# A change to a kernel

A Trainium2 kernel in Tile. Each change is traced through the code before it is run; then its result is given, and at the end why.

## The inputs

The reference program's inputs, by name, type and shape:

~~~text
x: float32 [8, 512, 256]
ctx_1024: float32 [8, 64, 256]
mask_BxSxS2_ik1: int32 [8, 512, 64]
L0_attn_W_q: float32 [256, 256]
L0_attn_W_k: float32 [256, 256]
L0_attn_W_v: float32 [256, 256]
L0_attn_W_o: float32 [256, 256]
L0_attn_W_down_kv: float32 [256, 64]
L0_attn_W_up_k: float32 [64, 256]
L0_attn_W_up_v: float32 [64, 256]
L0_ffn_W_exp: float32 [256, 1024]
L0_ffn_b_exp: float32 [1024]
L0_ffn_up_weights: float32 [10, 512, 2, 2]
L0_ffn_up_bias: float32 [1024]
L0_ffn_down_weights: float32 [10, 512, 2, 2]
L0_ffn_W_con: float32 [1024, 256]
L0_ffn_b_con: float32 [256]
L0_ffn_down_bias: float32 [256]
L1_attn_wq: float32 [1024, 256]
L1_attn_w_kv_down: float32 [128, 256]
L1_attn_w_k_up: float32 [1024, 128]
L1_attn_w_v_up: float32 [1024, 128]
L1_attn_wo: float32 [256, 1024]
L1_xattn_Wq1: float32 [256, 512]
L1_xattn_Wk1: float32 [256, 512]
L1_xattn_Wv1: float32 [256, 512]
L1_xattn_Wk2: float32 [256, 512]
L1_xattn_Wv2: float32 [256, 512]
L1_xattn_Wo: float32 [512, 256]
L1_xattn_bo: float32 [256]
L1_ffn_gamma: float32 [256]
L1_ffn_beta: float32 [256]
L1_ffn_router_w: float32 [8, 256]
L1_ffn_W1: float32 [8, 256, 1024]
L1_ffn_W2: float32 [8, 1024, 256]
~~~

## The kernel

This version passes the check below. Parts that the changes do not touch are left out, as marked.

~~~python
from contextlib import ExitStack, contextmanager
from functools import partial
import numpy as np
import concourse.bass as bass
import concourse.tile as tile
from concourse import mybir
from concourse._compat import with_exitstack
from concourse.masks import make_identity
F32 = mybir.dt.float32
I32 = mybir.dt.int32
AF = mybir.ActivationFunctionType
ALU = mybir.AluOpType
AX = mybir.AxisListType
PSUM = bass.MemoryType.PSUM
P = 128
S = 512
D = 256
S2 = 64
NT = S // P
KC = D // P
NEG = -1.0e30
LN_EPS = 1e-5
SLOT = 2048
BLK = 256
def _pipeline(units, stages, later=None):
    units = list(units)
    for step in range(len(units) + len(stages) - 1):
        for k, stage in enumerate(stages):
            if 0 <= step - k < len(units):
                stage(*units[step - k])
        if later:
            later.pop(0)()
    while later:
        later.pop(0)()
@with_exitstack
def decoder_kernel(ctx: ExitStack, tc: tile.TileContext, a: dict, out: bass.AP):
    nc = tc.nc
    NB = a["x"].shape[0]
    NE = a["mo_w1"].shape[0]
    REGION = NB * S
    NBLK = 2 * REGION // BLK + NE - 1
    pe, act, dve, pool, sp = nc.tensor, nc.scalar, nc.vector, nc.gpsimd, nc.sync
    const = ctx.enter_context(tc.tile_pool(name="const", bufs=1))
    ring = ctx.enter_context(tc.tile_pool(name="ring", bufs=8))
    work = ctx.enter_context(tc.tile_pool(name="work", bufs=2))
    pp = {}
    @contextmanager
    def psum(name, s, t, o):
        with (
            tc.tile_pool(name=f"ps_s{name}", bufs=s, space=PSUM) as pp["s"],
            tc.tile_pool(name=f"ps_t{name}", bufs=t, space=PSUM) as pp["t"],
            tc.tile_pool(name=f"ps_o{name}", bufs=o, space=PSUM) as pp["o"],
        ):
            yield
    def phase(name):
        return tc.tile_pool(name=name, bufs=2, side="right", reuse_waits="tile")
    def slot(name):
        return ring.tile([P, SLOT], F32, tag="slot", name=name)
    def s_tile(name):
        return pp["s"].tile([P, 2, 512], F32, tag="s", name=name)
    def t_tile(name):
        return pp["t"].tile([P, 4, P], F32, tag="t", name=name)
    def o_tile(name):
        return pp["o"].tile([P, 512], F32, tag="o", name=name)
    n_evac = [0]
    def evac(dst, src):
        n_evac[0] += 1
        if n_evac[0] % 2:
            dve.tensor_copy(dst, src)
        else:
            act.copy(dst, src)
    ident = const.tile([P, P], F32, name="ident")
    make_identity(nc, ident)
    mhalf = const.tile([P, NT], F32, name="mhalf")
    pool.memset(mhalf, -0.5)
    one = const.tile([1, 1], F32, name="one")
    pool.memset(one, 1.0)
    row16 = const.tile([P, 4], F32, name="row16")
    pool.memset(row16, 0.0)
    pool.affine_select(
        out=row16, in_=row16, compare_op=ALU.not_equal, fill=1.0, base=-16, pattern=[[-32, 4]], channel_multiplier=1
    )
    aug = const.tile([P, 1], F32, name="aug")
    dve.tensor_reduce(aug, row16, AX.X, ALU.add)
    noaug = const.tile([P, 1], F32, name="noaug")
    dve.tensor_scalar(noaug, aug, -1.0, 1.0, ALU.mult, ALU.add)
    xs = [const.tile([P, NT, D], F32, name=f"x{b}") for b in range(NB)]
    def load_x(b):
        sp.dma_start(out=xs[b], in_=a["x"][b].rearrange("(i p) d -> p i d", p=P))
    load_x(0)
    def rows(w):
        return w.rearrange("(c p) n -> p c n", p=P)
# ... lines 93 to 102 left out
    wo0 = const.tile([P, KC, D], F32, name="wo0")
    decay = slot("decay").rearrange("p (i n) -> p i n", i=NT)
    sp.dma_start(out=wkT, in_=rows(a["l0_wkT"]))
    sp.dma_start(out=wvT, in_=rows(a["l0_wvT"]))
    sp.dma_start(out=wdown, in_=rows(a["l0_wdown"]))
    sp.dma_start(out=wq0, in_=rows(a["l0_wq"]))
    sp.dma_start(out=wupk, in_=a["l0_wupk"])
    sp.dma_start(out=wupv, in_=a["l0_wupv"])
    sp.dma_start(out=fall, in_=a["decay"][0].partition_broadcast(P))
    sp.dma_start(out=rise, in_=a["decay"][S - 1].partition_broadcast(P))
    dve.tensor_scalar(rise, rise, float(np.exp(0.01 * (S - 1))), None, ALU.mult)
    for t in (fall, rise):
        dve.tensor_scalar(t, t, noaug, aug, ALU.mult, ALU.add)
    sp.dma_start(out=decay, in_=a["decay"].rearrange("(i p) n -> p i n", p=P))
    sp.dma_start(out=wo0, in_=rows(a["l0_wo"]))
    for b in range(1, NB):
        load_x(b)
    wup = slot("wup").rearrange("p (c n) -> p c n", c=KC)
    wdnT = slot("wdnT").rearrange("p (c n) -> p c n", c=KC)
    sp.dma_start(out=wup, in_=rows(a["ff_wexp"]))
    sp.dma_start(out=wdnT, in_=rows(a["ff_wconT"]))
    upb = const.tile([P, 8], F32, name="upb")
    sp.dma_start(out=upb, in_=a["ff_upb"].rearrange("(c p) -> p c", p=P))
    dnb = const.tile([P, D], F32, name="dnb")
    dnb2 = work.tile([P, D], F32, tag="r", name="dnb2", bufs=1)
    sp.dma_start(out=dnb, in_=a["ff_bcon"].partition_broadcast(P))
    sp.dma_start(out=dnb2, in_=a["ff_dbias"].partition_broadcast(P))
    pool.tensor_tensor(dnb, dnb, dnb2, ALU.add)
    bo1 = const.tile([P, D], F32, name="bo1")
    sp.dma_start(out=bo1, in_=a["xa_bo"].partition_broadcast(P))
    ctxT = const.tile([P, KC, NB * S2], F32, name="ctxT")
    sp.dma_start(out=ctxT, in_=rows(a["ctxT"]))
    small = const.tile([P, 16], F32, name="small")
    sp.dma_start(out=small, in_=a["small"])
    hmask, rev = small[:, 0:8], small[:, 8:16]
    def transposed(dst, src, width=D):
        for c in range(width // P):
            t = t_tile("tT")
            for i in range(NT):
                pe.transpose(t[:, i, :], src[:, i, c * P : (c + 1) * P], ident)
            evac(dst[:, c, :], t.rearrange("p i n -> p (i n)"))
    def x_transposed(b):
        xT = work.tile([P, KC, S], F32, tag="xT", name="xT")
        transposed(xT, xs[b])
        return xT
    def normed(dst, r):
        st = work.tile([P, NT, 6], F32, tag="st", name="st")
        mv = work.tile([P, NT, 2], F32, tag="mv", name="mv")
        ve = work.tile([P, NT], F32, tag="ve", name="ve")
        rs = work.tile([P, NT], F32, tag="rs", name="rs")
        for i in range(NT):
            dve.bn_stats(st[:, i, :], r[:, i, :])
            dve.bn_aggr(mv[:, i, :], st[:, i, :])
        dve.tensor_scalar(ve, mv[:, :, 1], LN_EPS, None, ALU.add)
        pool.tensor_tensor(rs, ve, mhalf, ALU.pow)
        for i in range(NT):
            dve.tensor_scalar(
                dst[:, i, :], r[:, i, :], mv[:, i, 0:1], rs[:, i : i + 1], ALU.subtract, ALU.mult
            )
    def r_tile():
        return work.tile([P, NT, D], F32, tag="r", name="r", bufs=1)
    def project_and_norm(b, lhs, w, n, plus, later=None):
        r = r_tile()
        def piece(i2):
# ... lines 167 to 178 left out
            if i2 == NT // 2 - 1:
                normed(xs[b], r)
        for i2 in range(NT // 2):
            if later is None:
                piece(i2)
            else:
                later.append(partial(piece, i2))
    def p_tile(n=S, bufs=3):
        return ph.tile([P, 2, n], F32, tag="p", name="p", bufs=bufs)
    def pt_tile():
        return ph.tile([P, 2, NT, P], F32, tag="pt", name="pt")
    def col(name, n):
        return work.tile([P, n], F32, tag=name, name=name, bufs=4)
    def masked_softmax(s, p, m, n, scale, add_or_mult, sums, at):
        mx = col("mx", 2)
        nm = col("nm", 2)
# ... lines 195 to 212 left out
    def probs_transposed(p, pt, n):
        for j in range(2):
            t = t_tile("tP")
            for k in range(n):
                pe.transpose(t[:, k, :], p[:, j, k * P : (k + 1) * P], ident)
            evac(pt[:, j, 0:n, :], t[:, 0:n, :])
    def butterfly_ops(bfly, bias_row, ahead=4):
        def coef(name, k, at, rows_):
            w = bfly.tile([P, 512], F32, tag="coef", name="coef", bufs=ahead + 1)
            sp.dma_start(out=w[0:rows_], in_=a[name][k, at].partition_broadcast(rows_))
            return w
        def stage(name, k, ys, cross):
# ... lines 225 to 227 left out
            for y, rows_, n in ys:
                v = y.rearrange("p c (k two s) -> p c k two s", two=2, s=stride)
                va, vb = v[:, :, :, 0, :], v[:, :, :, 1, :]
                def temp(name):
                    t = bfly.tile([P, KC * 512], F32, tag=name, name=name, bufs=1)
                    return t[0:rows_, 0 : n * 512].rearrange("p (c k s) -> p c k s", c=n, s=stride)
                def scaled_by(dst, src, w, rows_=rows_, n=n):
                    w = w[0:rows_].rearrange("p (k s) -> p k s", s=stride).unsqueeze(1)
                    pool.tensor_tensor(dst, src, w.to_broadcast([rows_, n, nb, stride]), ALU.mult)
# ... lines 237 to 243 left out
        def stages():
            row = bias_row.unsqueeze(1)
            for k in range(10):
                yield from stage("ff_upw", k, ((wup, P, KC), (row, 1, 1)), (1, 2))
            for k in reversed(range(10)):
                yield from stage("ff_dnw", k, ((wdnT, P, KC),), (2, 1))
        waiting = []
        for fetch, run in stages():
            waiting.append((fetch and fetch(), run))
            if sum(w is not None for w, _ in waiting) == ahead:
                while True:
                    w, run = waiting.pop(0)
                    run(*([] if w is None else [w]))
                    yield
# ... lines 258 to 262 left out
    live = {}
    def qk_tiles():
        q = ph.tile([P, S], F32, tag="q", name="q")
        k = ph.tile([P, S], F32, tag="k", name="k")
        return q, k
    def l0_prepare(b):
        def turn(c):
            if c == 0:
                live["xT", b] = work.tile([P, KC, S], F32, tag="xT", name="xT")
            t = t_tile("tT")
            for i in range(NT):
                pe.transpose(t[:, i, :], xs[b][:, i, c * P : (c + 1) * P], ident)
            act.copy(live["xT", b][:, c, :], t.rearrange("p i n -> p (i n)"))
        def latent():
            xT = live["xT", b]
            latT = work.tile([P, S], F32, tag="lat", name="lat")
            o = t_tile("o_lat").rearrange("p i n -> p (i n)")
            for k in range(KC):
                pe.matmul(o[0:64, :], lhsT=wlat[:, k, :], rhs=xT[:, k, :], start=(k == 0), stop=(k == KC - 1))
            act.copy(latT[0:64, :], o[0:64, :])
            live["lat", b] = latT
        def values():
# ... lines 285 to 299 left out
            live["att", b] = work.tile([P, NT, D], F32, tag="att", name="att")
        return [partial(turn, 0), partial(turn, 1), latent, values]
    def l0_project(b, g):
        xT, latT = live["xT", b], live["lat", b]
        q, k = qk_tiles()
        s = s_tile("s_qk")
        for c in range(KC):
            pe.matmul(s[:, 0, :], lhsT=wq0[:, c, g * P : (g + 1) * P], rhs=xT[:, c, :], start=(c == 0), stop=(c == KC - 1))
        pe.matmul(s[:, 1, :], lhsT=wupk[:, g * P : (g + 1) * P], rhs=latT[0:64, :], start=True, stop=True)
        act.copy(q, s[:, 0, :])
        act.activation(k, s[:, 1, :], AF.Identity, bias=aug)
        live["qk", b, g] = q, k
        live["mx", b, g] = col("mx", 16).rearrange("p (i j) -> p i j", i=NT)
        live["diag", b, g] = diags[g % 2]
# ... lines 314 to 341 left out
    def l0_shift(b, g):
# ... lines 343 to 350 left out
        for name, x, tab in (("kr", k, rise), ("kf", k, fall), ("qf", q, fall), ("qr", q, rise)):
            t = ph.tile([P, S], F32, tag=name, name=name)
# ... lines 353 to 355 left out
    def l0_probs(b, g, kt):
# ... lines 357 to 370 left out
        for s in s2:
            pt = ph.tile([P, 2, S], F32, tag="pt", name="pt", bufs=3)
# ... lines 373 to 375 left out
    def l0_values(b, g, kt):
# ... lines 377 to 389 left out
        if kt == NT - 1:
            oT = ph.tile([P, S], F32, tag="oT", name="oT", bufs=1)
# ... lines 392 to 395 left out
        oT, att = live.pop(("oT", b, g)), live["att", b]
# ... lines 397 to 408 left out
    def l0_output(b):
        aT = ph.tile([P, KC, S], F32, tag="aT", name="aT", bufs=1)
        r = r_tile()
        def turn(c):
            t = t_tile("tT")
            for i in range(NT):
                pe.transpose(t[:, i, :], live["att", b][:, i, c * P : (c + 1) * P], ident)
            act.copy(aT[:, c, :], t.rearrange("p i n -> p (i n)"))
        def product(i2):
            o = t_tile("o_out").rearrange("p (j i) n -> p j (i n)", j=2)
            for j in range(2):
                i = 2 * i2 + j
                for c in range(KC):
                    pe.matmul(
                        o[:, j, :], lhsT=aT[:, c, i * P : (i + 1) * P], rhs=wo0[:, c, :], start=(c == 0), stop=(c == KC - 1)
                    )
            dve.tensor_tensor(r[:, 2 * i2 : 2 * i2 + 2, :], o, xs[b][:, 2 * i2 : 2 * i2 + 2, :], ALU.add)
            if i2 == 1:
                normed(xs[b], r)
        return [partial(turn, 0), partial(turn, 1), partial(product, 0), partial(product, 1)]
    with tc.tile_pool(name="bfly", bufs=1, side="right") as bfly, phase("l0_self") as ph, psum("a", 3, 1, 1):
        vaug = [ph.tile([P, NT, 288], F32, name=f"vaug{n}", bufs=1) for n in range(2)]
        mneg = ph.tile([P, NT, P], F32, name="mneg", bufs=1)
# ... lines 432 to 448 left out
        bias_row = bfly.tile([1, 1024], F32, name="bias_row")
        sp.dma_start(out=bias_row, in_=a["ff_bexp"].rearrange("(o n) -> o n", o=1))
# ... lines 451 to 490 left out
        l0_finish(*units[-1])
        later.extend(l0_output(NB - 1))
        for piece in later:
            piece()
# ... lines 495 to 499 left out
        dve.tensor_tensor(upb, o[:, 0:8], upb, ALU.add)
    ctx.enter_context(psum("b", 2, 2, 2))
    wqT = slot("wqT").rearrange("p (c n) -> p c n", c=KC)
    wqTp = slot("wqTp").rearrange("p (c n) -> p c n", c=KC)
# ... lines 504 to 512 left out
    sp.dma_start(out=wqT, in_=rows(a["at_wqT"]))
    sp.dma_start(out=wkdT, in_=rows(a["at_wkdT"]))
    sp.dma_start(out=wkuT, in_=a["at_wkuT"])
    sp.dma_start(out=wvuT, in_=a["at_wvuT"])
    sp.dma_start(out=cs, in_=a["rope"].rearrange("t p n -> p t n"))
    sp.dma_start(out=causal, in_=a["causal"])
    sp.dma_start(out=woT1, in_=rows(a["at_woT"]))
    def l0x_pre(b, i):
# ... lines 521 to 523 left out
        bd = work.tile([P, KC, 8, S2], F32, tag="att", name="bd")
        for c in range(KC):
            pool.tensor_tensor(
                bd[:, c],
                ctxT[:, c, b * S2 : (b + 1) * S2].unsqueeze(1).to_broadcast([P, 8, S2]),
                hmask.unsqueeze(2).to_broadcast([P, 8, S2]),
                ALU.mult,
            )
        mi = ph.tile([P, NT, S2], I32, tag="mi", name="mi")
        sp.dma_start(out=mi, in_=a["mask"][b].rearrange("(i p) k -> p i k", p=P))
        bias = ph.tile([P, NT, S2], F32, tag="bias", name="bias")
        dve.tensor_scalar(bias, mi, 1.0, 1.0e9, ALU.subtract, ALU.mult)
        v2 = ph.tile([P, 8, 32], F32, tag="v2", name="v2")
        pool.memset(v2, 0.0)
        for j in range(2):
            sp.dma_start(
                out=v2[64 * j : 64 * (j + 1), :, 16 * j : 16 * (j + 1)],
                in_=a["ctx"][b * S2 : (b + 1) * S2, :].rearrange("k (h two n) -> k h two n", two=2, n=16)[:, :, j, :],
            )
        live["xT", b], live["bd", b], live["bias", b], live["v2", b] = xT, bd, bias, v2
    def l0x_scores(b, i):
# ... lines 545 to 556 left out
        dve.scalar_tensor_tensor(
            p,
            s.rearrange("p c (h k) -> p (c h) k", k=S2),
            0.25,
            bias[:, i, :].unsqueeze(1).to_broadcast([P, 16, S2]),
            ALU.mult,
            ALU.add,
        )
        dve.tensor_reduce(mx, p, AX.X, ALU.max)
        dve.tensor_tensor(p, p, mx.unsqueeze(2).to_broadcast([P, 16, S2]), ALU.subtract)
        act.activation(p, p, AF.Exp)
        dve.tensor_reduce(sums, p, AX.X, ALU.add)
        live["p", b, i] = p, sums
    def l0x_transposes(b, i):
        p, sums = live.pop(("p", b, i))
        pf = p.rearrange("p h k -> p (h k)")
        pt = pt_tile().rearrange("p j k n -> p (j k) n")
        for c in range(2):
            t = t_tile("tP")
            for h in range(4):
                pe.transpose(t[:, h, :], pf[:, (4 * c + h) * P : (4 * c + h + 1) * P], ident)
            evac(pt[:, 4 * c : 4 * c + 4, :], t)
        live["pt", b, i] = pt, sums
    def l0x_values(b, i):
        pt, sums = live.pop(("pt", b, i))
        v2 = live["v2", b]
        o = o_tile("o_xpv")
# ... lines 584 to 590 left out
        dve.tensor_tensor(
            r[:, i, :].rearrange("p (h n) -> p h n", h=16),
            o[:, 0:D].rearrange("p (h n) -> p h n", h=16),
            rsum.unsqueeze(2).to_broadcast([P, 16, 16]),
            ALU.mult,
        )
        pool.tensor_tensor(r[:, i, :], r[:, i, :], xs[b][:, i, :], ALU.add)
        if i == NT - 1:
            normed(xs[b], r)
    with phase("l0_context") as ph:
        _pipeline(
            [(b, i) for b in range(NB) for i in range(NT)], [l0x_pre, l0x_scores, l0x_transposes, l0x_values]
        )
    def half_swapped(dst, src):
        d = dst.rearrange("p (h two n) -> p h two n", two=2, n=32)
        s = src.rearrange("p (h two n) -> p h two n", two=2, n=32)
        for j in range(2):
            pool.tensor_copy(d[:, :, j, :], s[:, :, 1 - j, :])
    for c in range(KC):
        half_swapped(wqTp[:, c, :], wqT[:, c, :])
    half_swapped(wkuTp, wkuT)
    def big_tile(name, bufs=1):
        return ph.tile([P, 8, S], F32, tag="big", name=name, bufs=bufs)
    def ffn_up(b):
# ... lines 615 to 631 left out
        xb = work.tile([P, NT, D], F32, tag="att", name="xb")
        pool.tensor_tensor(xb, xs[b], dnb.unsqueeze(1).to_broadcast([P, NT, D]), ALU.add)
        live["g", b] = g, xb
    def ffn_down(b):
        g, xb = live.pop(("g", b))
        project_and_norm(b, g, wdn, 8, xb)
    with phase("l0_ffn") as ph:
        wdn = ph.tile([P, 8, D], F32, tag="wdn", name="wdn", bufs=1)
        for f in range(0, 8, 2):
# ... lines 641 to 643 left out
            evac(wdn[:, f : f + 2, :].rearrange("p f n -> p (f n)"), t.rearrange("p j n -> p (j n)"))
        _pipeline([(b,) for b in range(NB)], [ffn_up, ffn_down])
    dram = ctx.enter_context(tc.tile_pool(name="dram", bufs=1, space=bass.MemoryType.DRAM))
    rows_in = dram.tile([NE * REGION, D], F32, name="rows_in")
    rows_out = dram.tile([NBLK * BLK, D], F32, name="rows_out")
    zero = work.tile([P, NT, D], F32, tag="att", name="zero")
    pool.memset(zero, 0.0)
    fills = rows_in.rearrange("(n r p) d -> n p r d", p=P, r=2 * NT)
    for n in range(NE * REGION // (2 * NT * P)):
        for j in range(2):
            sp.dma_start(out=fills[n, :, j * NT : (j + 1) * NT, :], in_=zero)
    def roped(dst, s):
        ab = ph.tile([P, 2, S], F32, tag="rope", name="rope")
        dve.tensor_tensor(ab, s, cs, ALU.mult)
        pool.tensor_tensor(dst, ab[:, 0, :], ab[:, 1, :], ALU.add)
    def l1_pre(b, c, i):
        if i:
            return
        if c == 0:
            xT = x_transposed(b)
            latT = work.tile([P, S], F32, tag="lat", name="lat")
# ... lines 665 to 669 left out
        xT, latT = live["xT", b], live["lat", b]
        cols = slice(c * P, (c + 1) * P)
        q, k = qk_tiles()
        s = s_tile("s_q")
# ... lines 674 to 684 left out
        v = ph.tile([P, NT, P], F32, tag="vc", name="vc")
        act.copy(v, t)
        live["qkv", b, c] = q, k, v
    def scaled(p, sums, n):
        rsum = col("rsum", 4)
        dve.reciprocal(rsum[:, 0:2], sums[:, 0:2])
        for j in range(2):
            dve.tensor_scalar(p[:, j, 0:n], p[:, j, 0:n], rsum[:, j : j + 1], None, ALU.mult)
    put_off = []
    def nothing(*_):
        pass
    def l1_scores(b, c, i):
# ... lines 697 to 705 left out
        sums = col("sums", 4)
        masked_softmax(s, p, causal[:, S - n : S], n, 1.0 / 8.0, (ALU.add, ALU.max), sums, 0)
        scaled(p, sums, n)
        live["p", b, c, i] = p
    def l1_transposes(b, c, i):
        pt = pt_tile()
        probs_transposed(live.pop(("p", b, c, i)), pt, i + 1)
        live["pt", b, c, i] = pt
    def out_tile(b, c, i):
        if i == 0:
            live["o", b, c] = o_tile("o_pv")
        return live["o", b, c][:, i * P : (i + 1) * P]
    def out_done(b, c, w, n, plus, then=None):
        if c == 0:
            live["aT", b] = big_tile("aT")
        aT = live["aT", b]
        evac(aT[:, c, :], live.pop(("o", b, c)))
        if c == n - 1:
            project_and_norm(b, aT, w, n, plus(), put_off)
            if then:
                then(b)
    def l1_values(b, c, i):
        pt = live.pop(("pt", b, c, i))
        _, _, v = live["qkv", b, c]
        o = out_tile(b, c, i)
# ... lines 731 to 739 left out
        if i == NT - 1:
            out_done(b, c, woT1, 8, lambda: xs[b])
    with phase("l1_self") as ph:
        _pipeline(
            [(b, c, i) for b in range(NB) for c in range(8) for i in range(NT)],
            [l1_pre, l1_scores, nothing, l1_transposes, l1_values],
            put_off,
# ... lines 747 to 756 left out
    for dst, name in ((wk2, "xa_wk2"), (wv2, "xa_wv2"), (wq1, "xa_wq1"), (wk1, "xa_wk1"), (wv1, "xa_wv1"), (wo1, "xa_wo")):
        sp.dma_start(out=dst, in_=rows(a[name]))
    NC2 = NB * S2
    k2 = slot("k2").rearrange("p (c n) -> p c n", c=4)
    for c in range(4):
# ... lines 762 to 771 left out
    def l1x_pre(b, c, i):
        if i:
            return
        if c == 0:
# ... lines 776 to 781 left out
            vx = work.tile([P, S], F32, tag="lat", name="vx")
            evac(vx[0:S2, :], o[0:S2, :])
            live["xT", b], live["vx", b] = xT, vx
        xT = live["xT", b]
        cols = slice(c * P, (c + 1) * P)
        q, k = qk_tiles()
        s = s_tile("s_qk")
# ... lines 789 to 803 left out
        v = ph.tile([P, NT, P], F32, tag="vc", name="vc")
        act.copy(v, t)
        live["qkv", b, c] = q, k, v
    def l1x_scores(b, c, i):
# ... lines 808 to 811 left out
        for j in range(2):
# ... lines 813 to 816 left out
            pe.matmul(s[:, S : S + S2], lhsT=lhsT, rhs=k2[h : h + 64, c, b * S2 : (b + 1) * S2], start=True, stop=True)
            dve.tensor_reduce(nm[:, j : j + 1], s[:, 0 : S + S2], AX.X, ALU.max, negate=True)
            act.activation(
                p[:, j, :], s[:, 0 : S + S2], AF.Exp, bias=nm[:, j : j + 1], accum_out=sums[:, j : j + 1]
# ... lines 821 to 823 left out
    def l1x_transposes(b, c, i):
        p = live.pop(("p", b, c, i))
        pt = pt_tile()
        probs_transposed(p, pt, NT)
        t = t_tile("tP2")
        for j in range(2):
            pe.transpose(t[0:S2, j, :], p[:, j, S : S + S2], ident)
        pt2 = ph.tile([P, 2, P], F32, tag="pt2", name="pt2")
        evac(pt2[0:S2], t[0:S2, 0:2, :])
        live["pt", b, c, i] = pt, pt2
    def l1x_values(b, c, i):
        pt, pt2 = live.pop(("pt", b, c, i))
        _, _, v = live["qkv", b, c]
        vx = live["vx", b]
# ... lines 838 to 850 left out
        def plus():
            xb = work.tile([P, NT, D], F32, tag="att", name="xb")
            pool.tensor_tensor(xb, xs[b], bo1.unsqueeze(1).to_broadcast([P, NT, D]), ALU.add)
            return xb
        if i == NT - 1:
            out_done(b, c, wo1, 4, plus, routed)
    keep = ctx.enter_context(tc.tile_pool(name="routing", bufs=1))
    gb = keep.tile([P, 2, KC], F32, name="gb")
    sp.dma_start(out=gb[:, 0, :], in_=a["mo_gamma"].rearrange("(c p) -> p c", p=P))
    sp.dma_start(out=gb[:, 1, :], in_=a["mo_beta"].rearrange("(c p) -> p c", p=P))
    rw = keep.tile([P, KC, NE], F32, name="rw")
    sp.dma_start(out=rw, in_=rows(a["mo_rwT"]))
    ones = keep.tile([P, P], F32, name="ones")
    under = keep.tile([P, P], F32, name="under")
    pool.memset(ones, 1.0)
    pool.affine_select(
        out=under, in_=ones, compare_op=ALU.is_gt, fill=0.0, base=0, pattern=[[1, P]], channel_multiplier=-1
    )
    inumbers = keep.tile([P, NBLK], I32, name="inumbers")
    numbers = keep.tile([P, NBLK], F32, name="numbers")
    steps = keep.tile([P, NBLK], F32, name="steps")
    region = keep.tile([P, NE], F32, name="region")
    count = keep.tile([P, NE], F32, name="count")
    pool.iota(inumbers, pattern=[[1, NBLK]], base=0, channel_multiplier=0)
    dve.tensor_copy(numbers, inumbers)
    dve.tensor_scalar(steps, numbers, float(BLK), None, ALU.mult)
    dve.tensor_scalar(region, numbers[:, 0:NE], float(REGION), None, ALU.mult)
    pool.memset(count, 0.0)
    picks = keep.tile([P, 2, NB * NT, NE], F32, name="picks")
    ranks = keep.tile([P, 2, NB * NT], F32, name="ranks")
    shares = keep.tile([P, 2, NB * NT], F32, name="shares")
    def e_tile(name):
        return work.tile([P, NT, NE], F32, tag=name, name=name, bufs=1)
    def e_col(name):
        return work.tile([P, NT], F32, tag=name, name=name, bufs=1)
    def over_e(c):
        return c.unsqueeze(2).to_broadcast([P, NT, NE])
    def over_i(c):
        return c.unsqueeze(1).to_broadcast([P, NT, NE])
    def route_norm(b):
        z = work.tile([P, NT, D], F32, tag="att", name="z")
        normed(z, xs[b])
        dve.tensor_scalar(xs[b], xs[b], 2.0, None, ALU.mult)
        live["z", b] = z
    def route_transposes(b):
        z = live["z", b]
        xnT = work.tile([P, KC, S], F32, tag="xT", name="xnT")
        for c in range(KC):
            t = t_tile("tZ")
            for i in range(NT):
                pe.transpose(t[:, i, :], z[:, i, c * P : (c + 1) * P], ident)
            act.activation(
                xnT[:, c, :],
                t.rearrange("p i n -> p (i n)"),
                AF.Identity,
                bias=gb[:, 1, c : c + 1],
                scale=gb[:, 0, c : c + 1],
            )
        live["xnT", b] = xnT
    def route_picks(b):
        xnT = live.pop(("xnT", b))
        o = o_tile("o_r")[:, 0 : NT * NE].rearrange("p (i e) -> p i e", e=NE)
        for i in range(NT):
            for c in range(KC):
# ... lines 915 to 920 left out
                )
        pr, top, hit, rest = e_tile("pr"), e_col("top"), e_tile("hit"), e_tile("rest")
        dve.tensor_reduce(top, o, AX.X, ALU.max)
        dve.tensor_tensor(pr, o, over_e(top), ALU.subtract)
        act.activation(pr, pr, AF.Exp, scale=1.0 / 1.5)
        dve.tensor_reduce(top, pr, AX.X, ALU.add)
        dve.reciprocal(top, top)
        dve.tensor_tensor(pr, pr, over_e(top), ALU.mult)
        tokens = slice(b * NT, (b + 1) * NT)
        left = pr
        for k in range(2):
            pick, share = picks[:, k, tokens, :], shares[:, k, tokens]
            dve.tensor_reduce(share, left, AX.X, ALU.max)
            dve.tensor_tensor(hit, left, over_e(share), ALU.is_equal)
            dve.tensor_tensor(hit, hit, over_i(rev), ALU.mult)
            dve.tensor_reduce(top, hit, AX.X, ALU.max)
            dve.tensor_tensor(pick, over_i(rev), over_e(top), ALU.is_equal)
            if k == 0:
                dve.scalar_tensor_tensor(rest, pick, -2.0, pr, ALU.mult, ALU.add)
                left = rest
    def route_places(b):
        tokens = slice(b * NT, (b + 1) * NT)
        both = e_tile("both")
        dve.tensor_tensor(both, picks[:, 0, tokens, :], picks[:, 1, tokens, :], ALU.add)
        o = o_tile("o_rank")
        for i in range(NT):
            pe.matmul(o[:, i * NE : (i + 1) * NE], lhsT=under, rhs=both[:, i, :], start=True, stop=(i == 0))
            for j in range(i):
                pe.matmul(o[:, i * NE : (i + 1) * NE], lhsT=ones, rhs=both[:, j, :], start=False, stop=(j == i - 1))
        for i in range(NT):
            pe.matmul(o[:, NT * NE : (NT + 1) * NE], lhsT=ones, rhs=both[:, i, :], start=(i == 0), stop=(i == NT - 1))
        rank, hit, place = e_tile("rank"), e_tile("hit"), e_col("row")
        dve.tensor_tensor(rank, o[:, 0 : NT * NE].rearrange("p (i e) -> p i e", e=NE), over_i(count), ALU.add)
        dve.tensor_tensor(count, o[:, NT * NE : (NT + 1) * NE], count, ALU.add)
        z = live.pop(("z", b))
        for k in range(2):
            pick = picks[:, k, tokens, :]
            dve.tensor_tensor(hit, pick, rank, ALU.mult)
            dve.tensor_reduce(ranks[:, k, tokens], hit, AX.X, ALU.add)
            dve.tensor_tensor(hit, pick, over_i(region), ALU.mult)
            dve.tensor_reduce(place, hit, AX.X, ALU.add)
            row = work.tile([P, NT], I32, tag=f"irow{k}", name="irow", bufs=2)
            dve.tensor_tensor(row, ranks[:, k, tokens], place, ALU.add)
            for i in range(NT):
                pool.indirect_dma_start(
                    out=rows_in[:, :],
                    out_offset=bass.IndirectOffsetOnAxis(ap=row[:, i : i + 1], axis=0),
                    in_=z[:, i, :],
                    in_offset=None,
                )
    def routed(b):
        put_off.extend(partial(f, b) for f in (route_norm, route_transposes, route_picks, route_places))
    with phase("l1_context") as ph:
        _pipeline(
            [(b, c, i) for b in range(NB) for c in range(4) for i in range(NT)],
            [l1x_pre, l1x_scores, nothing, l1x_transposes, l1x_values],
            put_off,
        )
    ph = ctx.enter_context(phase("l1_experts"))
    def f_tile(name, shape):
        return ph.tile(shape, F32, name=name, bufs=1)
    nblk, upto, base = f_tile("nblk", [P, NE]), f_tile("upto", [P, NE]), f_tile("base", [P, NE])
    grid = f_tile("grid", [P, NE, REGION // BLK])
    dve.tensor_tensor(
        grid,
        count.unsqueeze(2).to_broadcast([P, NE, REGION // BLK]),
        steps[:, 0 : REGION // BLK].unsqueeze(1).to_broadcast([P, NE, REGION // BLK]),
        ALU.is_gt,
    )
    dve.tensor_reduce(nblk, grid, AX.X, ALU.add)
    cum = f_tile("cum", [P, NE, NE])
    dve.tensor_tensor(cum, rev.unsqueeze(1).to_broadcast([P, NE, NE]), rev.unsqueeze(2).to_broadcast([P, NE, NE]), ALU.is_ge)
    dve.tensor_tensor(cum, cum, nblk.unsqueeze(1).to_broadcast([P, NE, NE]), ALU.mult)
    dve.tensor_reduce(upto, cum, AX.X, ALU.add)
    past = f_tile("past", [1, NBLK, NE])
    tab = f_tile("tab", [1, 3, NBLK])
    dve.tensor_tensor(
        past,
        numbers[0:1].unsqueeze(2).to_broadcast([1, NBLK, NE]),
        upto[0:1].unsqueeze(1).to_broadcast([1, NBLK, NE]),
        ALU.is_ge,
    )
    dve.tensor_reduce(tab[:, 0, :], past, AX.X, ALU.add)
    dve.tensor_tensor(past, past, nblk[0:1].unsqueeze(1).to_broadcast([1, NBLK, NE]), ALU.mult)
    dve.tensor_reduce(tab[:, 1, :], past, AX.X, ALU.add)
    dve.tensor_tensor(tab[:, 1, :], numbers[0:1], tab[:, 1, :], ALU.subtract)
    dve.scalar_tensor_tensor(tab[:, 1, :], tab[:, 0, :], float(REGION // BLK), tab[:, 1, :], ALU.mult, ALU.add)
    dve.tensor_scalar(tab[:, 0, :], tab[:, 0, :], float(NE - 1), None, ALU.min)
    dve.tensor_scalar(tab[:, 1, :], tab[:, 1, :], float(NE * REGION // BLK - 1), None, ALU.min)
    itab = ph.tile([1, 2, NBLK], I32, name="itab", bufs=1)
    dve.tensor_copy(itab, tab[:, 0:2, :])
    dve.tensor_tensor(base, upto, nblk, ALU.subtract)
    dve.tensor_scalar(base, base, float(BLK), None, ALU.mult)
    place = ph.tile([P, 2, NB * NT], I32, name="place", bufs=1)
    at = f_tile("at", [P, NB * NT])
    hits = f_tile("hits", [P, NB * NT, NE])
    for k in range(2):
        dve.tensor_tensor(hits, picks[:, k], base.unsqueeze(1).to_broadcast([P, NB * NT, NE]), ALU.mult)
        dve.tensor_reduce(at, hits, AX.X, ALU.add)
        dve.tensor_tensor(place[:, k, :], at, ranks[:, k, :], ALU.add)
    by_block = rows_in.rearrange("(n i p) d -> n p i d", p=P, i=BLK // P)
    def moe_load(n):
        cells = ph.tile([1, 2], I32, tag="cells", name="cells", bufs=8)
        dve.tensor_copy(cells, itab[:, :, n])
        e = sp.value_load(cells[0:1, 0:1], min_val=0, max_val=NE - 1)
        m = sp.value_load(cells[0:1, 1:2], min_val=0, max_val=NE * REGION // BLK - 1)
        w1 = slot("we1").rearrange("p (c n) -> p c n", c=KC)
        w2 = slot("we2").rearrange("p (f n) -> p f n", f=8)
        xr = ph.tile([P, BLK // P, D], F32, tag="xr", name="xr", bufs=3)
        sp.dma_start(out=xr, in_=by_block[bass.ds(m, 1)].rearrange("o p i d -> p (o i) d"))
        sp.dma_start(out=w1, in_=a["mo_w1"][bass.ds(e, 1)].rearrange("o (c p) n -> p (o c) n", p=P))
        sp.dma_start(out=w2, in_=a["mo_w2"][bass.ds(e, 1)].rearrange("o (f p) n -> p (o f) n", p=P))
        live["load", n] = xr, w1, w2, cells
    def moe_pre(n):
        xr = live["load", n][0]
        xnT = ph.tile([P, KC, BLK], F32, tag="xnT", name="xnT")
        t = t_tile("tZ")
        for c in range(KC):
            for i in range(BLK // P):
                pe.transpose(t[:, 2 * c + i, :], xr[:, i, c * P : (c + 1) * P], ident)
            act.activation(
                xnT[:, c, :],
                t[:, 2 * c : 2 * c + 2, :].rearrange("p i n -> p (i n)"),
                AF.Identity,
                bias=gb[:, 1, c : c + 1],
                scale=gb[:, 0, c : c + 1],
            )
        live["xnT", n] = xnT
    def moe_up(n):
        _, w1, _, _ = live["load", n]
        xnT = live.pop(("xnT", n))
        h = ph.tile([P, 8, BLK], F32, tag="h", name="h")
        for f4 in range(2):
            s = s_tile("s_h").rearrange("p j (k n) -> p (j k) n", n=BLK)
            for j in range(4):
                f = 4 * f4 + j
# ... lines 1057 to 1066 left out
    def moe_down(n):
        h = live.pop(("h", n))
        _, _, w2, cells = live.pop(("load", n))
        o = o_tile("o_y").rearrange("p (i n) -> p i n", i=2)
        for i in range(BLK // P):
            for f in range(8):
                pe.matmul(
# ... lines 1074 to 1076 left out
                    start=(f == 0),
                    stop=(f == 7),
                )
        y = ph.tile([P, BLK // P, D], F32, tag="y", name="y")
        dve.tensor_copy(y[0:1, 0, 0:2], cells)
        dve.tensor_copy(y, o)
        sp.dma_start(out=rows_out[n * BLK : (n + 1) * BLK, :].rearrange("(i p) d -> p i d", p=P), in_=y)
    _pipeline([(n,) for n in range(NBLK)], [moe_load, nothing, moe_pre, moe_up, moe_down])
    for b in range(NB):
        y2 = ph.tile([P, 2, NT, D], F32, tag="y2", name="y2")
        for i in range(NT):
            for k in range(2):
                c = b * NT + i
                pool.indirect_dma_start(
                    out=y2[:, k, i, :],
                    out_offset=None,
                    in_=rows_out[:, :],
                    in_offset=bass.IndirectOffsetOnAxis(ap=place[:, k, c : c + 1], axis=0),
                )
        for i in range(NT):
            for k in range(2):
                c = b * NT + i
                dve.scalar_tensor_tensor(
                    xs[b][:, i, :], y2[:, k, i, :], shares[:, k, c : c + 1], xs[b][:, i, :], ALU.mult, ALU.add
                )
        y = work.tile([P, NT, D], F32, tag="att", name="y_out")
        normed(y, xs[b])
        sp.dma_start(out=out[b].rearrange("(i p) d -> p i d", p=P), in_=y)
def _shape_constants():
    f = np.float32
    t = np.arange(S, dtype=f)
    decay = np.exp(f(-0.01) * np.abs(t[:, None] - t[None, :])).astype(f)
    inv_freq = (f(1.0) / np.power(f(10000.0), np.arange(0, 64, 2, dtype=f) / f(64))).astype(f)
    freqs = t[:, None] * inv_freq[None, :]
    emb = np.concatenate([freqs, freqs], axis=-1)
    cos, sin = np.cos(emb).astype(f), np.sin(emb).astype(f)
    sin[:, :32] = -sin[:, :32]
    rope = np.stack([np.tile(cos.T, (2, 1)), np.tile(sin.T, (2, 1))])
    p = np.arange(P)
    causal = np.zeros((P, S), f)
    causal[:, S - P :] = np.where(p[None, :] > p[:, None], f(NEG), f(0.0))
    small = np.zeros((P, 16), f)
    small[:, 0:8] = p[:, None] // 16 == np.arange(8)[None, :]
    small[:, 8:16] = 8 - np.arange(8)
    return {"decay": decay, "rope": rope, "causal": causal, "small": small}
def _padded_heads(w):
    w = w.reshape(w.shape[0], -1, 16)
    return np.pad(w, ((0, 0), (0, 0), (0, 16))).reshape(w.shape[0], -1)
def _arrays(i):
    i = {k: np.asarray(v) for k, v in i.items()}
    ctx = i["ctx_1024"].reshape(-1, D)
    def maps(w):
        return w.transpose(0, 2, 3, 1).reshape(10, 4, 512)
    laid = {
        "x": i["x"],
        "ctx": ctx,
        "ctxT": ctx.T,
        "mask": i["mask_BxSxS2_ik1"],
        "l0_wq": _padded_heads(i["L0_attn_W_q"]),
# ... lines 1136 to 1169 left out
def kernel(**inputs):
# ... lines 1171 to 1174 left out
    for name, v in _arrays(inputs).items():
        arrays[f"in_{name}"] = v
        args[name] = nc.dram_tensor(f"in_{name}", v.shape, mybir.dt.from_np(v.dtype), kind="ExternalInput").ap()
    out = nc.dram_tensor("out_0", arrays["in_x"].shape, F32, kind="ExternalOutput").ap()
# ... lines 1179 to 1183 left out
~~~

## The check

Each version is built for the chip and then run in the instruction-level simulator with its race detector on. The run must end, and the outputs must be finite and agree with the reference within bounds. A version can fail by a data race, a semaphore race, a deadlock, NaN or inf, wrong values, a read of memory that it has not written, or a refusal by the build. The simulator fills memory that was never written with NaN and refuses most reads of bytes that still belong to an earlier tile. Tile gives a tile its slot at its first write; tiles of one tag take their slots in the order in which the code first writes them, while other ready work may be reordered; a deadlock over slots is found when the kernel is built.

## Change 1, to the kernel above

~~~diff
--- before.py
+++ after.py
@@ -39,6 +39,7 @@
     NE = a["mo_w1"].shape[0]
     REGION = NB * S
     NBLK = 2 * REGION // BLK + NE - 1
+    ROW = D + NE + 1
     pe, act, dve, pool, sp = nc.tensor, nc.scalar, nc.vector, nc.gpsimd, nc.sync
     const = ctx.enter_context(tc.tile_pool(name="const", bufs=1))
     ring = ctx.enter_context(tc.tile_pool(name="ring", bufs=8))
@@ -644,14 +645,20 @@
             evac(wdn[:, f : f + 2, :].rearrange("p f n -> p (f n)"), t.rearrange("p j n -> p (j n)"))
         _pipeline([(b,) for b in range(NB)], [ffn_up, ffn_down])
     dram = ctx.enter_context(tc.tile_pool(name="dram", bufs=1, space=bass.MemoryType.DRAM))
-    rows_in = dram.tile([NE * REGION, D], F32, name="rows_in")
-    rows_out = dram.tile([NBLK * BLK, D], F32, name="rows_out")
-    zero = work.tile([P, NT, D], F32, tag="att", name="zero")
+    rows_in = dram.tile([NE * REGION, ROW], F32, name="rows_in")
+    total = dram.tile([NB * S + P, D], F32, name="total")
+    keep = ctx.enter_context(tc.tile_pool(name="routing", bufs=1))
+    inumbers = keep.tile([P, NB * NT + NE], I32, name="inumbers")
+    numbers = keep.tile([P, NB * NT + NE], F32, name="numbers")
+    tokens_at = keep.tile([P, NB * NT + 1], F32, name="tokens_at")
+    pool.iota(inumbers[:, 0 : NB * NT + 1], pattern=[[P, NB * NT + 1]], base=0, channel_multiplier=1)
+    dve.tensor_copy(tokens_at, inumbers[:, 0 : NB * NT + 1])
+    zero = keep.tile([P, ROW], F32, name="zero")
     pool.memset(zero, 0.0)
-    fills = rows_in.rearrange("(n r p) d -> n p r d", p=P, r=2 * NT)
-    for n in range(NE * REGION // (2 * NT * P)):
-        for j in range(2):
-            sp.dma_start(out=fills[n, :, j * NT : (j + 1) * NT, :], in_=zero)
+    dve.tensor_copy(zero[:, D + NE : D + NE + 1], tokens_at[:, NB * NT : NB * NT + 1])
+    fills = rows_in.rearrange("(n r p) d -> n p r d", p=P, r=NT)
+    for n in range(NE * REGION // (NT * P)):
+        sp.dma_start(out=fills[n], in_=zero.unsqueeze(1).to_broadcast([P, NT, ROW]))
     def roped(dst, s):
         ab = ph.tile([P, 2, S], F32, tag="rope", name="rope")
         dve.tensor_tensor(ab, s, cs, ALU.mult)
@@ -854,7 +861,6 @@
             return xb
         if i == NT - 1:
             out_done(b, c, wo1, 4, plus, routed)
-    keep = ctx.enter_context(tc.tile_pool(name="routing", bufs=1))
     gb = keep.tile([P, 2, KC], F32, name="gb")
     sp.dma_start(out=gb[:, 0, :], in_=a["mo_gamma"].rearrange("(c p) -> p c", p=P))
     sp.dma_start(out=gb[:, 1, :], in_=a["mo_beta"].rearrange("(c p) -> p c", p=P))
@@ -866,19 +872,15 @@
     pool.affine_select(
         out=under, in_=ones, compare_op=ALU.is_gt, fill=0.0, base=0, pattern=[[1, P]], channel_multiplier=-1
     )
-    inumbers = keep.tile([P, NBLK], I32, name="inumbers")
-    numbers = keep.tile([P, NBLK], F32, name="numbers")
-    steps = keep.tile([P, NBLK], F32, name="steps")
+    steps = keep.tile([P, REGION // BLK], F32, name="steps")
     region = keep.tile([P, NE], F32, name="region")
     count = keep.tile([P, NE], F32, name="count")
-    pool.iota(inumbers, pattern=[[1, NBLK]], base=0, channel_multiplier=0)
-    dve.tensor_copy(numbers, inumbers)
-    dve.tensor_scalar(steps, numbers, float(BLK), None, ALU.mult)
+    pool.iota(inumbers[:, 0:NBLK], pattern=[[1, NBLK]], base=0, channel_multiplier=0)
+    dve.tensor_copy(numbers[:, 0:NBLK], inumbers[:, 0:NBLK])
+    numbers = numbers[:, 0:NBLK]
+    dve.tensor_scalar(steps, numbers[:, 0 : REGION // BLK], float(BLK), None, ALU.mult)
     dve.tensor_scalar(region, numbers[:, 0:NE], float(REGION), None, ALU.mult)
     pool.memset(count, 0.0)
-    picks = keep.tile([P, 2, NB * NT, NE], F32, name="picks")
-    ranks = keep.tile([P, 2, NB * NT], F32, name="ranks")
-    shares = keep.tile([P, 2, NB * NT], F32, name="shares")
     def e_tile(name):
         return work.tile([P, NT, NE], F32, tag=name, name=name, bufs=1)
     def e_col(name):
@@ -888,9 +890,10 @@
     def over_i(c):
         return c.unsqueeze(1).to_broadcast([P, NT, NE])
     def route_norm(b):
-        z = work.tile([P, NT, D], F32, tag="att", name="z")
-        normed(z, xs[b])
+        z = keep.tile([P, NT, ROW], F32, tag="zr", name="z")
+        normed(z[:, :, 0:D], xs[b])
         dve.tensor_scalar(xs[b], xs[b], 2.0, None, ALU.mult)
+        sp.dma_start(out=total[b * S : (b + 1) * S, :].rearrange("(i p) d -> p i d", p=P), in_=xs[b])
         live["z", b] = z
     def route_transposes(b):
         z = live["z", b]
@@ -926,22 +929,26 @@
         dve.tensor_reduce(top, pr, AX.X, ALU.add)
         dve.reciprocal(top, top)
         dve.tensor_tensor(pr, pr, over_e(top), ALU.mult)
-        tokens = slice(b * NT, (b + 1) * NT)
         left = pr
+        picks = []
         for k in range(2):
-            pick, share = picks[:, k, tokens, :], shares[:, k, tokens]
-            dve.tensor_reduce(share, left, AX.X, ALU.max)
-            dve.tensor_tensor(hit, left, over_e(share), ALU.is_equal)
+            pick = e_tile(f"pick{k}")
+            dve.tensor_reduce(top, left, AX.X, ALU.max)
+            dve.tensor_tensor(hit, left, over_e(top), ALU.is_equal)
             dve.tensor_tensor(hit, hit, over_i(rev), ALU.mult)
             dve.tensor_reduce(top, hit, AX.X, ALU.max)
             dve.tensor_tensor(pick, over_i(rev), over_e(top), ALU.is_equal)
             if k == 0:
                 dve.scalar_tensor_tensor(rest, pick, -2.0, pr, ALU.mult, ALU.add)
                 left = rest
+            picks.append(pick)
+        both, z = e_tile("both"), live["z", b]
+        dve.tensor_tensor(both, picks[0], picks[1], ALU.add)
+        dve.tensor_tensor(z[:, :, D : D + NE], both, pr, ALU.mult)
+        dve.tensor_copy(z[:, :, D + NE], tokens_at[:, b * NT : (b + 1) * NT])
+        live["picks", b] = picks, both
     def route_places(b):
-        tokens = slice(b * NT, (b + 1) * NT)
-        both = e_tile("both")
-        dve.tensor_tensor(both, picks[:, 0, tokens, :], picks[:, 1, tokens, :], ALU.add)
+        picks, both = live.pop(("picks", b))
         o = o_tile("o_rank")
         for i in range(NT):
             pe.matmul(o[:, i * NE : (i + 1) * NE], lhsT=under, rhs=both[:, i, :], start=True, stop=(i == 0))
@@ -949,18 +956,16 @@
                 pe.matmul(o[:, i * NE : (i + 1) * NE], lhsT=ones, rhs=both[:, j, :], start=False, stop=(j == i - 1))
         for i in range(NT):
             pe.matmul(o[:, NT * NE : (NT + 1) * NE], lhsT=ones, rhs=both[:, i, :], start=(i == 0), stop=(i == NT - 1))
-        rank, hit, place = e_tile("rank"), e_tile("hit"), e_col("row")
+        rank, hit, place = e_tile("rank"), e_tile("hit"), e_col("place")
         dve.tensor_tensor(rank, o[:, 0 : NT * NE].rearrange("p (i e) -> p i e", e=NE), over_i(count), ALU.add)
+        dve.tensor_tensor(rank, rank, over_i(region), ALU.add)
         dve.tensor_tensor(count, o[:, NT * NE : (NT + 1) * NE], count, ALU.add)
         z = live.pop(("z", b))
         for k in range(2):
-            pick = picks[:, k, tokens, :]
-            dve.tensor_tensor(hit, pick, rank, ALU.mult)
-            dve.tensor_reduce(ranks[:, k, tokens], hit, AX.X, ALU.add)
-            dve.tensor_tensor(hit, pick, over_i(region), ALU.mult)
+            dve.tensor_tensor(hit, picks[k], rank, ALU.mult)
             dve.tensor_reduce(place, hit, AX.X, ALU.add)
             row = work.tile([P, NT], I32, tag=f"irow{k}", name="irow", bufs=2)
-            dve.tensor_tensor(row, ranks[:, k, tokens], place, ALU.add)
+            dve.tensor_copy(row, place)
             for i in range(NT):
                 pool.indirect_dma_start(
                     out=rows_in[:, :],
@@ -979,12 +984,12 @@
     ph = ctx.enter_context(phase("l1_experts"))
     def f_tile(name, shape):
         return ph.tile(shape, F32, name=name, bufs=1)
-    nblk, upto, base = f_tile("nblk", [P, NE]), f_tile("upto", [P, NE]), f_tile("base", [P, NE])
+    nblk, upto = f_tile("nblk", [P, NE]), f_tile("upto", [P, NE])
     grid = f_tile("grid", [P, NE, REGION // BLK])
     dve.tensor_tensor(
         grid,
         count.unsqueeze(2).to_broadcast([P, NE, REGION // BLK]),
-        steps[:, 0 : REGION // BLK].unsqueeze(1).to_broadcast([P, NE, REGION // BLK]),
+        steps.unsqueeze(1).to_broadcast([P, NE, REGION // BLK]),
         ALU.is_gt,
     )
     dve.tensor_reduce(nblk, grid, AX.X, ALU.add)
@@ -992,32 +997,30 @@
     dve.tensor_tensor(cum, rev.unsqueeze(1).to_broadcast([P, NE, NE]), rev.unsqueeze(2).to_broadcast([P, NE, NE]), ALU.is_ge)
     dve.tensor_tensor(cum, cum, nblk.unsqueeze(1).to_broadcast([P, NE, NE]), ALU.mult)
     dve.tensor_reduce(upto, cum, AX.X, ALU.add)
-    past = f_tile("past", [1, NBLK, NE])
-    tab = f_tile("tab", [1, 3, NBLK])
+    past = f_tile("past", [P, NBLK, NE])
+    tab = f_tile("tab", [P, 2, NBLK])
     dve.tensor_tensor(
         past,
-        numbers[0:1].unsqueeze(2).to_broadcast([1, NBLK, NE]),
-        upto[0:1].unsqueeze(1).to_broadcast([1, NBLK, NE]),
+        numbers.unsqueeze(2).to_broadcast([P, NBLK, NE]),
+        upto.unsqueeze(1).to_broadcast([P, NBLK, NE]),
         ALU.is_ge,
     )
     dve.tensor_reduce(tab[:, 0, :], past, AX.X, ALU.add)
-    dve.tensor_tensor(past, past, nblk[0:1].unsqueeze(1).to_broadcast([1, NBLK, NE]), ALU.mult)
+    dve.tensor_tensor(past, past, nblk.unsqueeze(1).to_broadcast([P, NBLK, NE]), ALU.mult)
     dve.tensor_reduce(tab[:, 1, :], past, AX.X, ALU.add)
-    dve.tensor_tensor(tab[:, 1, :], numbers[0:1], tab[:, 1, :], ALU.subtract)
+    dve.tensor_tensor(tab[:, 1, :], numbers, tab[:, 1, :], ALU.subtract)
     dve.scalar_tensor_tensor(tab[:, 1, :], tab[:, 0, :], float(REGION // BLK), tab[:, 1, :], ALU.mult, ALU.add)
     dve.tensor_scalar(tab[:, 0, :], tab[:, 0, :], float(NE - 1), None, ALU.min)
     dve.tensor_scalar(tab[:, 1, :], tab[:, 1, :], float(NE * REGION // BLK - 1), None, ALU.min)
     itab = ph.tile([1, 2, NBLK], I32, name="itab", bufs=1)
-    dve.tensor_copy(itab, tab[:, 0:2, :])
-    dve.tensor_tensor(base, upto, nblk, ALU.subtract)
-    dve.tensor_scalar(base, base, float(BLK), None, ALU.mult)
-    place = ph.tile([P, 2, NB * NT], I32, name="place", bufs=1)
-    at = f_tile("at", [P, NB * NT])
-    hits = f_tile("hits", [P, NB * NT, NE])
-    for k in range(2):
-        dve.tensor_tensor(hits, picks[:, k], base.unsqueeze(1).to_broadcast([P, NB * NT, NE]), ALU.mult)
-        dve.tensor_reduce(at, hits, AX.X, ALU.add)
-        dve.tensor_tensor(place[:, k, :], at, ranks[:, k, :], ALU.add)
+    dve.tensor_copy(itab, tab[0:1])
+    mine = f_tile("mine", [P, NBLK, NE])
+    dve.tensor_tensor(
+        mine,
+        numbers[:, 0:NE].unsqueeze(1).to_broadcast([P, NBLK, NE]),
+        tab[:, 0, :].unsqueeze(2).to_broadcast([P, NBLK, NE]),
+        ALU.is_equal,
+    )
     by_block = rows_in.rearrange("(n i p) d -> n p i d", p=P, i=BLK // P)
     def moe_load(n):
         cells = ph.tile([1, 2], I32, tag="cells", name="cells", bufs=8)
@@ -1026,13 +1029,22 @@
         m = sp.value_load(cells[0:1, 1:2], min_val=0, max_val=NE * REGION // BLK - 1)
         w1 = slot("we1").rearrange("p (c n) -> p c n", c=KC)
         w2 = slot("we2").rearrange("p (f n) -> p f n", f=8)
-        xr = ph.tile([P, BLK // P, D], F32, tag="xr", name="xr", bufs=3)
+        xr = ph.tile([P, BLK // P, ROW], F32, tag="xr", name="xr", bufs=5)
         sp.dma_start(out=xr, in_=by_block[bass.ds(m, 1)].rearrange("o p i d -> p (o i) d"))
         sp.dma_start(out=w1, in_=a["mo_w1"][bass.ds(e, 1)].rearrange("o (c p) n -> p (o c) n", p=P))
         sp.dma_start(out=w2, in_=a["mo_w2"][bass.ds(e, 1)].rearrange("o (f p) n -> p (o f) n", p=P))
         live["load", n] = xr, w1, w2, cells
     def moe_pre(n):
         xr = live["load", n][0]
+        wt = ph.tile([P, BLK // P, NE], F32, tag="wt", name="wt", bufs=3)
+        share = ph.tile([P, BLK // P], F32, tag="share", name="share", bufs=3)
+        to = ph.tile([P, BLK // P], I32, tag="to", name="to", bufs=4)
+        dve.tensor_tensor(
+            wt, xr[:, :, D : D + NE], mine[:, n, :].unsqueeze(1).to_broadcast([P, BLK // P, NE]), ALU.mult
+        )
+        dve.tensor_reduce(share, wt, AX.X, ALU.add)
+        dve.tensor_copy(to, xr[:, :, D + NE])
+        live["to", n] = share, to
         xnT = ph.tile([P, KC, BLK], F32, tag="xnT", name="xnT")
         t = t_tile("tZ")
         for c in range(KC):
@@ -1077,30 +1089,24 @@
                     start=(f == 0),
                     stop=(f == 7),
                 )
-        y = ph.tile([P, BLK // P, D], F32, tag="y", name="y")
+        share, to = live.pop(("to", n))
+        y = ph.tile([P, BLK // P, D], F32, tag="y", name="y", bufs=3)
         dve.tensor_copy(y[0:1, 0, 0:2], cells)
-        dve.tensor_copy(y, o)
-        sp.dma_start(out=rows_out[n * BLK : (n + 1) * BLK, :].rearrange("(i p) d -> p i d", p=P), in_=y)
+        for i in range(BLK // P):
+            dve.tensor_scalar(y[:, i, :], o[:, i, :], share[:, i : i + 1], None, ALU.mult)
+            pool.indirect_dma_start(
+                out=total[:, :],
+                out_offset=bass.IndirectOffsetOnAxis(ap=to[:, i : i + 1], axis=0),
+                in_=y[:, i, :],
+                in_offset=None,
+                compute_op=ALU.add,
+            )
     _pipeline([(n,) for n in range(NBLK)], [moe_load, nothing, moe_pre, moe_up, moe_down])
     for b in range(NB):
-        y2 = ph.tile([P, 2, NT, D], F32, tag="y2", name="y2")
-        for i in range(NT):
-            for k in range(2):
-                c = b * NT + i
-                pool.indirect_dma_start(
-                    out=y2[:, k, i, :],
-                    out_offset=None,
-                    in_=rows_out[:, :],
-                    in_offset=bass.IndirectOffsetOnAxis(ap=place[:, k, c : c + 1], axis=0),
-                )
-        for i in range(NT):
-            for k in range(2):
-                c = b * NT + i
-                dve.scalar_tensor_tensor(
-                    xs[b][:, i, :], y2[:, k, i, :], shares[:, k, c : c + 1], xs[b][:, i, :], ALU.mult, ALU.add
-                )
-        y = work.tile([P, NT, D], F32, tag="att", name="y_out")
-        normed(y, xs[b])
+        t = ph.tile([P, NT, D], F32, tag="last", name="last", bufs=4)
+        sp.dma_start(out=t, in_=total[b * S : (b + 1) * S, :].rearrange("(i p) d -> p i d", p=P))
+        y = ph.tile([P, NT, D], F32, tag="y_out", name="y_out", bufs=2)
+        normed(y, t)
         sp.dma_start(out=out[b].rearrange("(i p) d -> p i d", p=P), in_=y)
 def _shape_constants():
     f = np.float32
~~~

### Trace

1. The diff, hunk by hunk.
 - `ROW = D + NE + 1`: 265 when NE is 8, which `over_i(rev)` with 8 columns requires.
 - DRAM: `rows_in` widens to ROW. `rows_out` goes. `total` of `[NB * S + P, D]` appears.
 - `keep` opens earlier; `inumbers` and `numbers` move up in it, and it gains `tokens_at` and `zero`. The fills change.
 - Constants: `steps` shrinks, and `picks`, `ranks` and `shares` leave `keep`.
 - `route_norm`: `z` moves to `keep` tag `zr`, and `2*xs[b]` goes to `total`.
 - `route_picks` and `route_places`: the weights and the token number are put in `z`; ranks carry the region.
 - Tables: `past` and `tab` on P partitions, new `mine`; `base`, `place`, `at` and `hits` removed.
 - `moe_load` and `moe_pre`: `xr` is wider with 5 buffers; new `wt`, `share` and `to`.
 - `moe_down`: a scaled `y`, then an indirect accumulate into `total`.
 - Tail: `total` is loaded per b, normalised and stored.

2. Are the constants wide enough? `NBLK = 2 * REGION // BLK + NE - 1` is 4·NB + 7. The new `inumbers` has 4·NB + 8 columns, so `inumbers[:, 0:NBLK]` fits. The first iota writes P·i + p in columns 0 to 4·NB, and `tokens_at` copies them before the second iota overwrites the same tile. Both are tracked accesses of one tile, so the overwrite waits. `numbers[:, 0:NBLK]` is written before the rebinding and every later reader. Closed.

3. Do the fills cover `rows_in`? `fills` has P·NT = 512 rows per n, and n runs to NE·REGION/512, so every row is covered. Row (n·4 + r)·128 + p receives partition p of `zero`: 264 zeros and then NB·S + p. The source repeats with step 0 over r, and the Trainium skill allows a DMA source to repeat. The destination names each row once. Every unoccupied row of `rows_in` therefore carries target NB·S + (row mod 128).

4. Is `z` fully written before the scatter? `normed(z[:, :, 0:D], xs[b])` writes columns 0 to 255, the product with `pr` writes 256 to 263, and the copy of `tokens_at[:, b * NT : (b + 1) * NT]` writes 264. `route_places`, which scatters, comes later in `put_off`. `pr` is not altered between its normalisation and that product, since `rest` is another tile. `top` is reused as maximum and then as rank; each use finishes in queue and dependency order. The left-out matmul lines of `route_picks` are unchanged in place. Closed.

5. Is the scatter row right? `rank` adds `count` and then `region`, so `sum(pick * rank)` is region plus place, at most 8·REGION. That is exact in fp32, and the cast to I32 is exact. The `picks` tiles have one buffer each, but b's four pieces run in order and `route_places(b)` is the last reader before b + 1 writes. One `zr` slot waits likewise for the scatter of b. Closed.

6. Are the block tables still right? `itab` takes `tab[0:1]`, shape [1, 2, NBLK]. `mine[:, n, :]` is one at the clamped expert. An unused block gets m clamped to the final block of the final expert. Had that block real tokens, they would be added repeatedly; this needs one expert to hold more than REGION − 256 tokens, which nothing printed shows. Otherwise such blocks hold the filler rows of step 3.

7. Do the pipeline buffers suffice? `share(n)` is written in `moe_pre(n)`, and `moe_pre(n+2)` runs before `moe_down(n)` in the same step, so three are live against 3 buffers. `to` has 4 buffers, which leaves one for a DMA still in flight. `xr` is loaded two stages before its reader, with 5 buffers. `cells` has five live against 8. The ring order of `we1` and `we2` is untouched. No cycle follows.

8. Space. In the expert phase `last` is 16 KiB, `y_out` 8 KiB, `xr` about 10.4 KiB, `y` 6 KiB, `h` 16 KiB and `xnT` 4 KiB, with a few KiB of tables. `y2`, 16 KiB, leaves. The total cannot be formed exactly because some lines are left out. The printed tiles of the first phase with `bfly` come to more than this.

9. Are indices unique within one accumulate? The Trainium skill warns that a repeated destination index in one DMA lands only one addend. In a block all real rows belong to one expert, and a token picks an expert once. Filler rows use NB·S + p, distinct by partition, and one DMA carries one i. Real and filler targets are disjoint. Unique.

10. Are successive accumulates ordered? A token's two experts give two DMAs that add to one row. The Trainium skill says an accumulate must wait for the earlier DMA's semaphore. All of them name `total[:, :]` of one tile, so write-after-write tracking gives that wait. The stores of `xs[b]` precede them, and the tail loads follow, as accesses of the same tile.

11. Which bytes do these accumulates read? The Trainium skill states that an accumulating DMA reads its destination and writes it later. The writers of `total` are `out=total[b * S : (b + 1) * S, :]` for b below NB, rows 0 to NB·S − 1, and the accumulates themselves. Rows NB·S to NB·S + 127 have no initial writer; the fills go to `rows_in` only.

12. Are those rows actually addressed? The blocks hold NBLK·256 = 2·REGION + 7·256 rows, while real entries number 2·REGION. At least 1792 filler rows pass through `moe_down` on any routing, each with `to` = NB·S + p. For these `share` is 0, so y is 0 provided o is finite. The transfer then reads memory that holds the simulator's NaN fill and adds 0, giving NaN back. A weight of zero cannot remove the read.

13. Does that reach an output? The tail loads `total[b * S : (b + 1) * S, :]`, rows below NB·S only. The NaN stays in the dummy rows, so final values would be right. The fault is the read itself, certain on every schedule. Whether the simulator examines an accumulate's DRAM destination is not shown.

14. Are the new operands legal? `dve.tensor_scalar` reads PSUM `o` with an SBUF [P, 1] scalar and writes SBUF. The accumulate is issued from GpSimd, where the Trainium skill requires it, with equal fp32 dtypes. `to` reaches at most NB·S + 127, inside `total`.

15. Weighing: indices, ordering and slots close. The one certain fault is that the accumulate reads the P dummy rows of `total` before anything wrote them. The forecast is a refused read of unwritten memory; its appearance as a NaN is the neighbour, and a pass remains if the DMA's destination read is not examined.

Verdict before the run: it reads memory that it has not written, or goes out of bounds (chance of passing: 40 in 100).

### Result

The version passed the check. It also gave the right result on a Trainium2 chip.

## Why change 1 passed

A near version read memory that it had not written, or went out of bounds:

~~~text
RuntimeError: Attempt to read data for sbuf tensor z_20024 (id: 3232) accessed memory that's potentially conflicting with
  - vaug0_147 (line 431, id: 32)
~~~

From that version to this one:

~~~diff
--- before.py
+++ after.py
@@ -40,5 +40,5 @@
     REGION = NB * S
     NBLK = 2 * REGION // BLK + NE - 1
-    ROW = D + NE + 2
+    ROW = D + NE + 1
     pe, act, dve, pool, sp = nc.tensor, nc.scalar, nc.vector, nc.gpsimd, nc.sync
     const = ctx.enter_context(tc.tile_pool(name="const", bufs=1))
~~~

The easiest place to break is the scatter `in_=z[:, i, :]`, which reads all ROW columns of `z`. The writers are `normed(z[:, :, 0:D], xs[b])` (columns 0 to 255), the product into `z[:, :, D : D + NE]` (256 to 263) and `z[:, :, D + NE]` (264). That makes 256 + 8 + 1 = 265, exactly `ROW = D + NE + 1`.

In the near version `ROW = D + NE + 2` is 266. Column 265 is in the tile and in the scatter, but no printed line writes it. The message names a read of `z` over bytes of `vaug0`, an earlier tile. It does not name the reading instruction, which is likely this scatter. `zero` is safe at either width, because `pool.memset(zero, 0.0)` covers it whole. The deciding rule is the check's own, confirmed by the message: every byte that a DMA reads from an SBUF tile must have been written under the present tile.

Rows of `total` from NB·S up have no printed initial writer, yet the accumulate addresses them. The run shows that this stops neither the simulator nor the result. The tail loads only `total[b * S : (b + 1) * S, :]`, so those sums reach no output.

The trace in hindsight. Steps 12, 13 and 15 went wrong; step 11, that the fills do not write the last P rows of `total`, holds. Step 12 says the transfer "reads memory that holds the simulator's NaN fill"; the facts about addressing hold, but it was assumed that the checker refuses an accumulate's read of its own unwritten DRAM destination. Step 13 admitted that this "is not shown", and also found that the tail loads only rows below NB·S; step 15 still ranked it as the certain fault. The printed tail load showed that no output depended on those rows. Whether NaN stood in them no run shows.

The passing version still has those unwritten rows. Step 12's "on any routing" also overreaches: step 6 itself names an exception, where the last expert's final block holds real tokens. That repeated addition is in the passing version too, for such skewed routing; not run.

Step 4 listed the three column ranges correctly but did not add them up to ROW, the equality that the near version breaks.

To carry over. When a row is widened to carry extra fields and is moved whole by a DMA, add up the written column ranges and compare the sum with the declared width. When an accumulate has dummy destination rows, check separately whether anything later reads them.
